# A change to a kernel

A Trainium2 kernel in raw Bass. Each change is traced through the code before it is run; then its result is given, and at the end why.

## The inputs

From the reference program:

~~~python
kernel_name = 'mk_adaln_attn_ffn_d1_seqx_r8_e28fe4'
~~~

The reference program's inputs, by name, type and shape:

~~~text
x: float32 [8, 128, 512]
itok_B_3_7: int32 [8]
itok_B_0_23: int32 [8]
L0_cond_weight: float32 [8, 512, 512]
L0_attn_wq: float32 [512, 512]
L0_attn_wk: float32 [128, 512]
L0_attn_wv: float32 [128, 512]
L0_attn_wo: float32 [512, 512]
L0_cond2_W: float32 [512, 512]
L0_cond2_b: float32 [512]
L0_cond2_lora_As: float32 [32, 512, 16]
L0_cond2_lora_Bs: float32 [32, 16, 512]
L0_ffn_gate_q: int32 [1376, 512]
L0_ffn_gate_scale: float32 [1376]
L0_ffn_gate_A: float32 [512, 32]
L0_ffn_gate_B: float32 [32, 1376]
L0_ffn_up_q: int32 [1376, 512]
L0_ffn_up_scale: float32 [1376]
L0_ffn_up_A: float32 [512, 32]
L0_ffn_up_B: float32 [32, 1376]
L0_ffn_down_q: int32 [512, 1376]
L0_ffn_down_scale: float32 [512]
L0_ffn_down_A: float32 [1376, 32]
L0_ffn_down_B: float32 [32, 512]
~~~

## The kernel

This version passes the check below. Parts that the changes do not touch are left out, as marked.

~~~python
from contextlib import ExitStack
import concourse.bass as bass
from concourse import mybir
ALU = mybir.AluOpType
ACT = mybir.ActivationFunctionType
AX_X = mybir.AxisListType.X
F32 = mybir.dt.float32
F32R = mybir.dt.float32r
BF16 = mybir.dt.bfloat16
I32 = mybir.dt.int32
P = 128
H = 512
KB = H // P
B, S = 8, 128
HALVES = 2
NB = B // HALVES
T = NB * S
NH, NKV, HD = 32, 8, 16
GROUPS = NH // NKV
PAIRS = NKV // 2
QK_SCALE = HD ** -0.5
ADAPTERS, SLOTS, R2 = 8, 32, 16
R = 32
I_TILES = 11
IP = I_TILES * P
PROJ = 6
Q_ZERO, Q_STEP, LR_SCALE, LORA_SCALE = 7.5, 0.005, 0.02, 2.0
D_CHUNKS = (I_TILES + 1) // 2
W_CHUNKS = I_TILES + D_CHUNKS
U_CHUNKS = W_CHUNKS - I_TILES % 2
PROJ_BANK = (4, 5, 6, 7, 0, 2)
ROT = 1 + GROUPS
S_BANK = (4, 5, 3)
ST_BANK = (6, 7)
LATE = D_CHUNKS - 3
ORDER = [x for s in range(8 * NB) for x in [("scores", s)] + ([("max", s // 8 - 1)] if s > 8 and s % 8 == 1 else [])]
ORDER.append(("max", NB - 1))
LEAD = 14
ON = NB - 1 + GROUPS
ST_ORDER = [0, 2, 4, 6, 1, 3, 5, 7]
MASKED = -1e30
REC = 0
EVACUATE_AT = 4
SHIFT_AT = 6
RECIPROCALS_AT = (25, 26, 27, 28, 32, 33, 34, 35)
VALUES_AT = (0, 2)
WARM = (8, 12, 12, 3, 2, 10)
def adaln_attn_ffn(nc, xT, ids, cond_w, proj_w, wo_w, c2_w, c2_b, c2_A, c2_B, gu_q, dn_q, scales,
                   gA, uA, gB, uB, dA, dB, rope_tab, causal, eye, key_rows, head_cols, out):
    with ExitStack() as ctx:
        def sb(name, shape, dt):
            return ctx.enter_context(nc.sbuf_tensor(name, shape, dt))
        def sem(name):
            return ctx.enter_context(nc.semaphore(name))
        bank = [ctx.enter_context(nc.psum_tensor(f"bank{k}", [P, T], F32)) for k in range(8)]
        projw = sb("projw", [P, 2, KB, PROJ * P], F32R)
        wow = sb("wow", [P, 2, KB, H], F32R)
        guA = sb("guA", [P, 2, KB, 4, R], F32R)
        guB = sb("guB", [P, 2, IP], F32R)
        dnA = sb("dnA", [P, I_TILES, 4, R], F32R)
        dnB = sb("dnB", [P, H], F32R)
        headsel = sb("headsel", [NH, NKV, P], F32R)
        rope = sb("rope", [P, 2, S], F32)
        maskq = sb("maskq", [P, NB * S], BF16)
        eyef = sb("eyef", [P, P], F32)
        eyeb = sb("eyeb", [P, P], BF16)
        keyrow = sb("keyrow", [P, 4], F32)
        headcol = sb("headcol", [NH, GROUPS], F32)
        headrow = sb("headrow", [NH, NKV], F32)
        ones2 = sb("ones2", [P, 2, 32], F32)
        scale = sb("scale", [P, 2 * I_TILES + KB], F32)
        bias2 = sb("bias2", [P, KB], F32)
        ids_sb = sb("ids_sb", [1, 2 * B], I32)
        xres = sb("xres", [P, KB, T], F32)
        with nc.sbuf_tensor("qlm0", [P, GROUPS, T], F32R) as qlm0:
            pass
        stage = sb("stage", [P, 4, 1024], F32)
        wf = sb("wf", [P, 2, 1024], F32R)
        vpad = sb("vpad", [P, NB, NKV, 32], F32)
        slots = sb("slots", [P, 8, T], F32)
        nrm = sb("nrm", [P, 2, T], F32)
        pv = sb("pv", [P, T], F32)
        khi = sb("khi", [P, 2, T], F32R)
        mx = sb("mx", [P, 2, NKV, GROUPS], F32)
        loraA = sb("loraA", [P, NB, KB, R2], F32)
        loraB = sb("loraB", [P, H], F32)
        lorah = sb("lorah", [P, T], F32)
        xc = sb("xc", [P, 2, KB, T], F32R)
        with nc.sbuf_tensor("rawp", [P, KB, PROJ * P], F32) as raw_proj:
            pass
        arena = sb("arena", [P, 3 * 4096], F32R)
        att = xc
        qhh = arena[:, 0:4096].rearrange("p (t j n) -> p t j n", t=2, j=GROUPS)
        x1 = arena[:, 0:4096].rearrange("p (a k n) -> p a k n", a=2, k=KB)
        khl = arena[:, 4096:8192].rearrange("p (g n) -> p g n", g=NKV)
        ksel = arena[:, 8192:12288].rearrange("p (g n) -> p g n", g=NKV)
# ... lines 97 to 109 left out
        U_SLOT = (2, 3, 6, 7)
        R_SLOT = (2, 4, 5, 6, 7)
        kdup = (slots[:, 3, :], nrm[:, 1, :])
        qlm = (qlm0[:, :, :], wf[:, :, :].rearrange("p a n -> p (a n)").rearrange("p (j n) -> p j n", j=GROUPS))
        def hid(n, part):
            if n < 4:
                return xcf[:, 1024 * n + 512 * part:1024 * n + 512 * part + 512]
            at = (1024 * (n - 4) if n < 8 else 8192 + 1024 * (n - 8)) + 512 * part
            return arena[:, at:at + 512]
        def f(ap):
            return ap.bitcast(F32)
        def wi(m):
            return (m + 2) % 4
        wi_uses = [len([m for m in range(W_CHUNKS) if wi(m) == s]) for s in range(4)]
        def wait_convert(eng, i, m):
            s = wi(m)
            eng.wait_ge(s_wi[s], 16 * (i * wi_uses[s] + m // 4 + 1))
            if 2 <= m < I_TILES + 2:
                eng.wait_ge(s_gu, i * I_TILES + m - 1)
            elif m >= I_TILES + 2:
                eng.wait_ge(s_dn, i * D_CHUNKS + m - I_TILES - 1)
        s_wi = [sem(f"s_wi{n}") for n in range(4)]
        s_gu = sem("s_gu")
        s_dn = sem("s_dn")
        s_wc = [sem(f"s_wc{n}") for n in range(NB)]
        s_x = [sem(f"s_xin{n}") for n in range(NB)]
        s_ids = sem("s_ids")
        s_rawp = [sem(f"s_rawp{n}") for n in range(KB)]
        s_condb = sem("s_condb")
        s_w2raw = sem("s_w2raw")
        s_raw = [sem(f"s_raw{n}") for n in range(4)]
        s_c2 = sem("s_c2")
        s_zeros = sem("s_zeros")
        s_la = sem("s_la")
        s_lb = sem("s_lb")
        s_reshi = sem("s_reshi")
        s_reslo = sem("s_reslo")
        s_w2lo = sem("s_w2lo")
        s_w2hi = sem("s_w2hi")
        s_wf = sem("s_wf")
        s_wfu = sem("s_wfu")
        s_hlo = sem("s_hlo")
        s_t = sem("s_t")
        s_y = sem("s_y")
        s_out = [sem(f"s_out{n}") for n in range(HALVES)]
        s_const = sem("s_const")
        s_projhi = sem("s_projhi")
        s_cond = sem("s_cond")
        s_xchi = sem("s_xchi")
        s_rope = sem("s_rope")
        s_kdup = [sem(f"s_kdup{n}") for n in range(2)]
        s_km = sem("s_km")
        s_sel = sem("s_sel")
        s_ksel = [sem(f"s_ksel{n}") for n in range(2)]
        s_ksin = sem("s_ksin")
        s_krope = sem("s_krope")
        s_projlo = sem("s_projlo")
        s_qhi = sem("s_qhi")
        s_proj = sem("s_proj")
        s_vT = sem("s_vT")
        s_on = sem("s_on")
        s_ahi = sem("s_ahi")
        s_ST = sem("s_ST")
        s_pused = sem("s_pused")
        s_exp = sem("s_exp")
        s_x1 = sem("s_x1")
        s_x1hi = sem("s_x1hi")
        s_xbhi = sem("s_xbhi")
        s_g = sem("s_g")
        s_th = sem("s_th")
        s_h = sem("s_h")
        s_hhi = sem("s_hhi")
        s_h1 = sem("s_h1")
        s_tgu = sem("s_tgu")
        s_sw = sem("s_sw")
        s_sin = sem("s_sin")
        s_cos = sem("s_cos")
        s_alo = sem("s_alo")
        s_p = sem("s_p")
        s_x1lo = sem("s_x1lo")
        s_init = sem("s_init")
        s_headrow = sem("s_headrow")
        s_xclo = sem("s_xclo")
        s_khi = sem("s_khi")
        s_klo = sem("s_klo")
        s_qlo = sem("s_qlo")
        s_S = sem("s_S")
        s_max = sem("s_max")
        s_mT = sem("s_mT")
        s_shift = sem("s_shift")
        s_shift2 = sem("s_shift2")
        s_pv = sem("s_pv")
        s_rec = sem("s_rec")
        s_vtr = sem("s_vtr")
        s_v = sem("s_v")
        s_wo = sem("s_wo")
        s_lh = sem("s_lh")
        s_lhs = sem("s_lhs")
        s_xblo = sem("s_xblo")
        s_zp = sem("s_zp")
        s_zhi = sem("s_zhi")
        s_z = sem("s_z")
        s_u = sem("s_u")
        s_dl = sem("s_dl")
        s_dno = sem("s_dno")
        block = ctx.enter_context(nc.Block())
        @block.sync
        def _(sp):
            def load_adapter(i, b):
                a = sp.value_load(ids_sb[0:1, i * NB + b:i * NB + b + 1], min_val=0, max_val=ADAPTERS - 1)
                sp.dma_start(adapter[b], cond_w[bass.ds(a, 1)].rearrange("a p n -> p (a n)")).then_inc(s_wc[b], 16)
            def load_x(i):
                for b in range(NB):
                    sp.dma_start(xres[:, :, S * b:S * b + S], xT[i, :, :, S * b:S * b + S]).then_inc(s_x[b], 16)
# ... lines 224 to 226 left out
            for i in range(HALVES):
# ... lines 228 to 249 left out
                def load_w2():
                    sp.wait_ge(s_ST, (i + 1) * 8 * NB)
                    sp.dma_start(stage_flat[:, 0:2048], c2_w).then_inc(s_w2raw, 16)
# ... lines 253 to 264 left out
                for m in range(W_CHUNKS):
# ... lines 266 to 271 left out
                    else:
                        sp.wait_ge(s_wf, i * W_CHUNKS + m - 3)
                        sp.wait_ge(s_wfu, i * U_CHUNKS + m - 3)
                    n = 512 if m == W_CHUNKS - 1 and I_TILES % 2 else 1024
                    src = gu_q[m] if m < I_TILES else dn_q[m - I_TILES, :, 0:n]
                    sp.dma_start(stage[:, s, 0:n].bitcast(I32), src).then_inc(s_wi[s], 16)
# ... lines 278 to 295 left out
        def _(act):
            for dst, src in ((rope[:, :, :], rope_tab), (maskq[:, :], causal), (eyef[:, :], eye),
                             (keyrow[:, :], key_rows), (headcol[:, :], head_cols), (scale[:, :], scales),
                             (bias2[:, :], c2_b)):
                act.dma_start(dst, src).then_inc(s_const, 16)
            def project_hi(k):
                act.wait_ge(s_rawp[k], 16)
                nc.scalar.activation(projw[:, 0, k, :], raw_proj[:, k, :], ACT.Copy).then_inc(s_projhi, 1)
            def resident_hi(r):
                act.wait_ge(s_raw[r], 16 if r == 0 else 32)
                if r == 0:
                    nc.scalar.activation(wow[:, 0, :, :], raw_wo, ACT.Copy).then_inc(s_reshi, 1)
                elif r == 1:
                    nc.scalar.activation(guB[:, 0, :], raw_B, ACT.Copy).then_inc(s_reshi, 1)
                    nc.scalar.activation(dnB[:, :], raw_dB, ACT.Copy).then_inc(s_reshi, 1)
                elif r == 2:
                    nc.scalar.activation(guB[:, 1, :], raw_B, ACT.Copy).then_inc(s_reshi, 1)
                    for c in (0, 1, 3):
                        nc.scalar.activation(dnA[:, :, c, :], raw_dA, ACT.Copy).then_inc(s_reshi, 1)
                else:
                    nc.scalar.activation(guA[:, :, :, :, :], raw_guA, ACT.Copy).then_inc(s_reshi, 1)
            for i in range(HALVES):
                if i == 0:
                    project_hi(0)
                for k in range(KB):
                    act.wait_ge(s_cond, i * KB + k + 1)
                    nc.scalar.activation(xc[:, 0, k, :], bank[k][:, :], ACT.Copy).then_inc(s_xchi, 1)
                if i == 0:
                    for k in range(1, KB):
                        project_hi(k)
                    act.wait_ge(s_const, 16 * 7)
                def k_hi(t):
                    act.wait_ge(s_kdup[t], 32 * (i + 1))
                    nc.scalar.activation(khi[64:128, t, :], kdup[t][64:128, :], ACT.Copy).then_inc(s_khi, 1)
                def k_masked(t):
                    act.wait_ge(s_klo, i * 2 + t + 1)
                    for g in range(4):
                        nc.scalar.activation(khl[:, 4 * t + g, :], kdup[t], ACT.Copy,
                                             scale=keyrow[:, g:g + 1]).then_inc(s_km, 1)
                def q_hi(j):
                    act.wait_ge(s_rope, i * GROUPS + j + 1)
                    if i == 0 and j == 0:
                        act.wait_ge(s_projlo, KB)
                    for t in range(2):
                        for r in (t, 1 - t):
                            nc.scalar.activation(qhh[64 * r:64 * r + 64, t, j, :], slots[64 * t:64 * t + 64, 4 + j, :],
                                                 ACT.Copy).then_inc(s_qhi, 1)
                k_hi(0)
                k_hi(1)
                k_masked(0)
                q_hi(0)
                k_masked(1)
                act.wait_ge(s_proj, i * PROJ + PROJ)
                nc.scalar.activation(nrm[:, 0, :], bank[PROJ_BANK[-1]][:, :], ACT.Copy).then_inc(s_vT, 1)
                for j in range(1, GROUPS):
                    q_hi(j)
                def copy_shift(b):
                    act.wait_ge(s_shift, i * NB + b + 1)
                    nc.scalar.activation(qlm[1][64:64 + NH, :, S * b:S * b + S],
                                         f(qlm[0][64:64 + NH, :, S * b:S * b + S]), ACT.Copy).then_inc(s_shift2, 1)
                def evacuate(b):
                    act.wait_ge(s_pused, i * 8 + 2 * b + 2)
                    if b:
                        act.wait_ge(s_on, i * ON + b)
                    nc.scalar.activation(pv[:, :], bank[0][:, :], ACT.Copy).then_inc(s_pv, 1)
                def attention_hi(b):
                    act.wait_ge(s_on, i * ON + b + 1)
                    nc.scalar.activation(att[:, 0, :, S * b:S * b + S],
                                         nrm[:, b % 2, :].rearrange("p (j n) -> p j n", j=GROUPS),
                                         ACT.Copy).then_inc(s_ahi, 1)
                copy_shift(0)
                for b in range(NB):
                    for n in range(NKV):
                        if b and n == EVACUATE_AT:
                            evacuate(b - 1)
                        act.wait_ge(s_ST, i * 32 + 8 * b + n + 1)
                        if b:
                            act.wait_ge(s_pused, i * 8 + 2 * b - (1 if n < 4 else 0))
                        nc.scalar.activation(slots[:, n, :], bank[ST_BANK[n % 2]][:, :], ACT.Exp,
                                             scale=QK_SCALE).then_inc(s_exp, 1)
                        if n == SHIFT_AT and b + 1 < NB:
                            copy_shift(b + 1)
                    if b:
                        attention_hi(b - 1)
                    if i == 0 and b < 3:
                        resident_hi(b)
                b = NB - 1
                for j in range(GROUPS):
                    act.wait_ge(s_on, i * ON + b + j + 1)
                    nc.scalar.activation(att[:, 0, j, S * b:S * b + S], nrm[:, b % 2, S * j:S * j + S],
                                         ACT.Copy).then_inc(s_ahi, 1)
                act.wait_ge(s_w2raw, i * 16 + 16)
                for k in range(KB):
                    nc.scalar.activation(w2[:, 0, k, :], raw_w2[:, k, :], ACT.Copy).then_inc(s_w2hi, 1)
                for k in range(KB):
                    act.wait_ge(s_x1, i * KB + k + 1)
                    nc.scalar.activation(x1[:, 0, k, :], xres[:, k, :], ACT.Copy).then_inc(s_x1hi, 1)
                if i == 0:
                    resident_hi(3)
                def convert(m):
                    if m == W_CHUNKS - 1 and I_TILES % 2:
                        return
                    wait_convert(act, i, m)
                    nc.scalar.activation(wf[:, m % 2, 512:1024], stage[:, wi(m), 512:1024].bitcast(I32), ACT.Copy,
                                         bias=-Q_ZERO).then_inc(s_wfu, 1)
                for k in range(KB):
                    act.wait_ge(s_c2, i * KB + k + 1)
                    nc.scalar.activation(xb[:, 0, k, :], bank[k][:, :], ACT.Identity,
                                         bias=bias2[:, k:k + 1]).then_inc(s_xbhi, 1)
                convert(0)
                convert(1)
                def tanh(n):
                    act.wait_ge(s_g, i * I_TILES + n + 1)
                    nc.scalar.activation(slots[:, 4 + n % 2, :], slots[:, n % 2, :], ACT.Tanh,
                                         scale=0.5).then_inc(s_th, 1)
                def hidden_hi(n):
                    act.wait_ge(s_h, i * I_TILES + n + 1)
                    nc.scalar.activation(hid(n, 0), slots[:, U_SLOT[n % 4], :], ACT.Copy).then_inc(s_hhi, 1)
                for n in range(I_TILES):
                    gate, up = bank[4 * (n % 2)], bank[4 * (n % 2) + 1]
                    convert(n + 2)
                    act.wait_ge(s_gu, i * I_TILES + n + 1)
                    if n >= 2:
                        act.wait_ge(s_h1, i * I_TILES + n - 1)
                    nc.scalar.activation(slots[:, n % 2, :], gate[:, :], ACT.Copy,
                                         scale=scale[:, n:n + 1]).then_inc(s_tgu, 1)
                    if n >= 4:
                        act.wait_ge(s_hlo, i * I_TILES + n - 3)
                    nc.scalar.activation(slots[:, U_SLOT[n % 4], :], up[:, :], ACT.Copy,
                                         scale=scale[:, I_TILES + n:I_TILES + n + 1]).then_inc(s_tgu, 1)
                    if n >= 1:
                        tanh(n - 1)
                    if n >= 2:
                        hidden_hi(n - 2)
                tanh(I_TILES - 1)
                hidden_hi(I_TILES - 2)
                hidden_hi(I_TILES - 1)
                for m in range(I_TILES + 2, W_CHUNKS):
                    convert(m)
        @block.gpsimd
        def _(pool):
            nc.gpsimd.memset(vpad[:, :, :, :], 0.0).then_inc(s_zeros, 1)
            nc.gpsimd.memset(ones2[:, :, :], 0.0).then_inc(s_zeros, 1)
            nc.gpsimd.memset(lorah[:, :], 0.0).then_inc(s_zeros, 1)
            nc.gpsimd.memset(loraB[:, :], 0.0).then_inc(s_zeros, 1)
            pool.wait_ge(s_zeros, 4)
            nc.gpsimd.memset(ones2[:, 0, 0:16], 1.0).then_inc(s_zeros, 1)
            nc.gpsimd.memset(ones2[:, 1, 16:32], 1.0).then_inc(s_zeros, 1)
            pool.wait_ge(s_const, 16 * 7)
            def resident_lo(r):
                sub = nc.gpsimd.tensor_tensor
                pool.wait_ge(s_reshi, (1, 3, 7, 8)[r])
                if r == 0:
                    sub(wow[:, 1, :, :], raw_wo, f(wow[:, 0, :, :]), ALU.subtract).then_inc(s_reslo, 1)
                elif r == 1:
                    pool.wait_ge(s_alo, 1)
                    sub(guB[96:128, 0, :], raw_B[96:128], f(guB[96:128, 0, :]), ALU.subtract).then_inc(s_reslo, 1)
                    sub(dnB[96:128, :], raw_dB[96:128], f(dnB[96:128, :]), ALU.subtract).then_inc(s_reslo, 1)
                    pool.wait_ge(s_reslo, 3)
                elif r == 2:
                    pool.wait_ge(s_alo, 2)
                    sub(guB[96:128, 1, :], raw_B[96:128], f(guB[96:128, 1, :]), ALU.subtract).then_inc(s_reslo, 1)
                    pool.wait_ge(s_reslo, 4)
                    sub(dnA[:, :, 2, :], raw_dA, f(dnA[:, :, 0, :]), ALU.subtract).then_inc(s_reslo, 1)
                else:
                    sub(guA[:, :, :, 2, :], raw_guA[:, :, :, 2, :], f(guA[:, :, :, 0, :]), ALU.subtract).then_inc(s_reslo, 1)
            for i in range(HALVES):
                def rotate(t):
                    x, sw = slots[:, R_SLOT[t], :], slots[:, t % 2, :]
                    pool.wait_ge(s_sw, i * ROT + t + 1)
                    sw3 = sw.rearrange("p (b n) -> p b n", b=NB)
                    sin = rope[:, 1:2, :].broadcast_to([P, NB, S])
                    nc.gpsimd.tensor_tensor(sw3, sw3, sin, ALU.mult).then_inc(s_sin, 1)
                    pool.wait_ge(s_sin, i * GROUPS + t)
                    pool.wait_ge(s_cos, i * ROT + t + 1)
                    nc.gpsimd.tensor_tensor(x, x, sw, ALU.add).then_inc(s_rope, 1)
                pool.wait_ge(s_init, 3)
                if i:
                    pool.wait_ge(s_dno, i * KB)
                for b in range(NB):
                    pool.dma_start(ksel[64:64 + NH, :, S * b:S * b + S], headsel[:, :, :]).then_inc(s_sel, 16)
                for t in range(1, ROT):
                    rotate(t)
                for t in range(2):
                    pool.wait_ge(s_km, i * 8 + 4 * t + 4)
                    pool.dma_start(ksel[0:64, 4 * t:4 * t + 4, :], khl[0:64, 4 * t:4 * t + 4, :]).then_inc(s_ksel[t], 16)
                def normalise(b):
                    pool.wait_ge(s_pv, i * (NB - 1) + b + 1)
                    pool.wait_ge(s_rec, i * 16 + 4 * b + 4)
                    nc.gpsimd.tensor_tensor(nrm[:, b % 2, :], pv[:, :], nrm[:, b % 2, :], ALU.mult).then_inc(s_on, 1)
                def attention_lo(b):
                    pool.wait_ge(s_ahi, i * ON + b + 1)
                    nc.gpsimd.tensor_tensor(att[:, 1, :, S * b:S * b + S],
                                            nrm[:, b % 2, :].rearrange("p (j n) -> p j n", j=GROUPS),
                                            f(att[:, 0, :, S * b:S * b + S]), ALU.subtract).then_inc(s_alo, 1)
                for b in range(NB):
                    for n in range(NKV):
                        if b and n == EVACUATE_AT + 1:
                            normalise(b - 1)
                        pool.wait_ge(s_exp, i * 32 + 8 * b + n + 1)
                        p = slots[:, n, :].rearrange("p (j q) -> p j q", j=GROUPS)
                        nc.gpsimd.affine_select(out=p, in_=p, compare_op=ALU.is_ge, fill=0.0, base=0,
                                                pattern=[[0, GROUPS], [1, S]],
                                                channel_multiplier=-1).then_inc(s_p, 1)
                    if b:
                        attention_lo(b - 1)
                    if i == 0 and b < 3:
                        resident_lo(b)
                b = NB - 1
                for j in range(GROUPS):
                    pool.wait_ge(s_ahi, i * ON + b + j + 1)
                    nc.gpsimd.tensor_tensor(att[:, 1, j, S * b:S * b + S], nrm[:, b % 2, S * j:S * j + S],
                                            f(att[:, 0, j, S * b:S * b + S]), ALU.subtract).then_inc(s_alo, 1)
                for k in range(KB):
                    pool.wait_ge(s_w2hi, i * KB + k + 1)
                    nc.gpsimd.tensor_tensor(w2[:, 1, k, :], raw_w2[:, k, :], f(w2[:, 0, k, :]),
                                            ALU.subtract).then_inc(s_w2lo, 1)
                for k in range(KB):
                    pool.wait_ge(s_x1hi, i * KB + k + 1)
                    nc.gpsimd.tensor_tensor(x1[:, 1, k, :], xres[:, k, :], f(x1[:, 0, k, :]),
                                            ALU.subtract).then_inc(s_x1lo, 1)
                if i == 0:
                    resident_lo(3)
                for n in range(I_TILES):
                    pool.wait_ge(s_hhi, i * I_TILES + n + 1)
                    nc.gpsimd.tensor_tensor(hid(n, 1), slots[:, U_SLOT[n % 4], :], f(hid(n, 0)),
                                            ALU.subtract).then_inc(s_hlo, 1)
        @block.vector
        def _(dve):
            dve.wait_ge(s_const, 16 * 7)
            nc.vector.tensor_scalar(scale[:, :], scale[:, :], Q_STEP, None, ALU.mult).then_inc(s_init, 1)
            nc.vector.tensor_copy(eyeb[:, :], eyef[:, :]).then_inc(s_init, 1)
            nc.vector.tensor_reduce(headrow[:, :], eyef[0:NH, 0:NH].rearrange("h (g j) -> h g j", j=GROUPS),
                                    AX_X, ALU.max).then_inc(s_headrow, 1)
            dve.wait_ge(s_headrow, 1)
            nc.vector.tensor_copy(headsel[:, :, :], headrow[:, :].rearrange("h (g o) -> h g o", o=1)
                                  .broadcast_to([NH, NKV, P])).then_inc(s_init, 1)
            def project_lo(k):
                dve.wait_ge(s_projhi, k + 1)
                nc.vector.tensor_tensor(projw[:, 1, k, :], raw_proj[:, k, :], f(projw[:, 0, k, :]),
                                        ALU.subtract).then_inc(s_projlo, 1)
            for i in range(HALVES):
                if i == 0:
                    project_lo(0)
                for k in range(KB):
                    dve.wait_ge(s_xchi, i * KB + k + 1)
                    nc.vector.tensor_tensor(xc[:, 1, k, :], bank[k][:, :], f(xc[:, 0, k, :]),
                                            ALU.subtract).then_inc(s_xclo, 1)
                if i == 0:
                    for k in range(1, KB):
                        project_lo(k)
                def rotate(t):
                    ps = bank[PROJ_BANK[t]]
                    dve.wait_ge(s_proj, i * PROJ + t + 1)
                    if t == 2:
                        dve.wait_ge(s_krope, i + 1)
                    if t >= 3:
                        dve.wait_ge(s_rope, i * GROUPS + t - 2)
                    nc.vector.stream_shuffle(slots[:, t % 2, :], ps[:, :],
                                             [16 * (p // 16) + (p + 8) % 16 for p in range(32)]).then_inc(s_sw, 1)
                    cos = rope[:, 0:1, :].broadcast_to([P, NB, S])
                    nc.vector.tensor_tensor(slots[:, R_SLOT[t], :].rearrange("p (b n) -> p b n", b=NB),
                                            ps[:, :].rearrange("p (b n) -> p b n", b=NB), cos,
                                            ALU.mult).then_inc(s_cos, 1)
                def rotate_k():
                    x, sw = slots[:, R_SLOT[0], :], slots[:, 0, :]
                    sw3 = sw.rearrange("p (b n) -> p b n", b=NB)
                    dve.wait_ge(s_sw, i * ROT + 1)
                    nc.vector.tensor_tensor(sw3, sw3, rope[:, 1:2, :].broadcast_to([P, NB, S]),
                                            ALU.mult).then_inc(s_ksin, 1)
                    dve.wait_ge(s_ksin, i + 1)
                    dve.wait_ge(s_cos, i * ROT + 1)
                    nc.vector.tensor_tensor(x, x, sw, ALU.add).then_inc(s_krope, 1)
                def k_lo(t):
                    dve.wait_ge(s_khi, i * 2 + t + 1)
                    nc.vector.tensor_tensor(kdup[t][64:128, :], kdup[t][64:128, :], f(khi[64:128, t, :]),
                                            ALU.subtract).then_inc(s_klo, 1)
                def q_lo(j):
                    dve.wait_ge(s_qhi, i * 16 + 4 * j + 3)
                    for t in range(2):
                        nc.vector.tensor_tensor(qlm[t][0:64, j, :], slots[64 * t:64 * t + 64, 4 + j, :],
                                                f(qhh[64 * t:64 * t + 64, t, j, :]), ALU.subtract).then_inc(s_qlo, 1)
                def maxima(s):
                    b, j, t = s // 8, s % 8 // 2, s % 2
                    at = S_BANK[ORDER.index(("scores", s)) % 3]
                    dve.wait_ge(s_S, i * 32 + s + 1)
                    nc.vector.tensor_reduce(mx[:, b % 2, 4 * t:4 * t + 4, j],
                                            bank[at][:, :].rearrange("p (g k) -> p g k", g=4),
                                            AX_X, ALU.max).then_inc(s_max, 1)
                def store_shift(b):
                    dve.wait_ge(s_mT, i * NB + b + 1)
                    at = S_BANK[ORDER.index(("max", b)) % 3]
                    mt = bank[at][0:NH, 0:S].rearrange("h (o q) -> h o q", o=1).broadcast_to([NH, GROUPS, S])
                    sel = headcol[:, :].rearrange("h (j o) -> h j o", o=1).broadcast_to([NH, GROUPS, S])
                    nc.vector.tensor_tensor(qlm[0][64:64 + NH, :, S * b:S * b + S], mt, sel,
                                            ALU.mult).then_inc(s_shift, 1)
                def reciprocal(b, j):
                    if j == 0:
                        dve.wait_ge(s_pused, i * 8 + 2 * b + 2)
                        if b >= 2:
                            dve.wait_ge(s_alo, i * ON + b - 1)
                    nc.vector.reciprocal(nrm[:, b % 2, S * j:S * j + S], bank[1 + b % 2][:, S * j:S * j + S]).then_inc(s_rec, 1)
                rotate(0)
                rotate_k()
                rotate(1)
                rotate(2)
                k_lo(0)
                k_lo(1)
                rotate(3)
                rotate(4)
                def read(n):
                    kind, at = ORDER[n]
                    (maxima if kind == "scores" else store_shift)(at)
                q_lo(0)
                read(0)
                read(1)
                q_lo(1)
                read(2)
                read(3)
                q_lo(2)
                for n in range(4, 8):
                    read(n)
                q_lo(3)
                for n in range(8, 11):
                    read(n)
                dve.wait_ge(s_vtr, i + 1)
                vt = bank[1][:, :].rearrange("p (b m c d) -> p b m c d", b=NB, m=PAIRS, c=2)
                vp = vpad[:, :, :, :].rearrange("p b (m c) n -> p b m c n", c=2)
                for c in range(2):
                    nc.vector.tensor_copy(vp[:, :, :, c, 16 * c:16 * c + 16], vt[:, :, :, c, :]).then_inc(s_v, 1)
                todo = [(b, j) for b in range(NB - 1) for j in range(GROUPS)]
                for n in range(11, len(ORDER)):
                    read(n)
                    if n in RECIPROCALS_AT:
                        reciprocal(*todo.pop(0))
                for b, j in todo:
                    reciprocal(b, j)
                b = NB - 1
                for j in range(GROUPS):
                    reciprocal(b, j)
                    dve.wait_ge(s_rec, i * 16 + 4 * b + j + 1)
                    nc.vector.tensor_tensor(nrm[:, b % 2, S * j:S * j + S], bank[0][:, S * j:S * j + S],
                                            nrm[:, b % 2, S * j:S * j + S], ALU.mult).then_inc(s_on, 1)
                for k in range(KB):
                    dve.wait_ge(s_wo, i * KB + k + 1)
                    nc.vector.tensor_tensor(xres[:, k, :], bank[4 + k][:, :], xres[:, k, :],
                                            ALU.add).then_inc(s_x1, 1)
                for b in range(NB):
                    dve.wait_ge(s_lh, i * NB + b + 1)
                    nc.vector.tensor_scalar(lorah[32 * b:32 * b + R2, S * b:S * b + S],
                                            bank[4][32 * b:32 * b + R2, 0:S], LORA_SCALE, None,
                                            ALU.mult).then_inc(s_lhs, 1)
                for k in range(KB):
                    dve.wait_ge(s_xbhi, i * KB + k + 1)
                    nc.vector.scalar_tensor_tensor(out=xb[:, 1, k, :], in0=bank[k][:, :], scalar=bias2[:, k:k + 1],
                                                   in1=f(xb[:, 0, k, :]), op0=ALU.add,
                                                   op1=ALU.subtract).then_inc(s_xblo, 1)
                def low_rank(k, w, ps):
                    dve.wait_ge(s_zp, i * 3 + k + 1)
                    nc.vector.tensor_copy(z[:, w, :], ps[:, :]).then_inc(s_zhi, 1)
                    dve.wait_ge(s_zhi, i * 3 + k + 1)
                    nc.vector.tensor_tensor(z[R:2 * R, w, :], ps[R:2 * R, :], f(z[R:2 * R, w, :]),
                                            ALU.subtract).then_inc(s_z, 1)
                def convert(m):
                    wait_convert(dve, i, m)
                    nc.vector.tensor_scalar(wf[:, m % 2, 0:512], stage[:, wi(m), 0:512].bitcast(I32), -Q_ZERO, None,
                                            ALU.add).then_inc(s_wf, 1)
                def hidden(n):
                    g, u, th = slots[:, n % 2, :], slots[:, U_SLOT[n % 4], :], slots[:, 4 + n % 2, :]
                    dve.wait_ge(s_th, i * I_TILES + n + 1)
                    nc.vector.scalar_tensor_tensor(out=th, in0=th, scalar=1.0, in1=g, op0=ALU.add,
                                                   op1=ALU.mult).then_inc(s_h1, 1)
                    dve.wait_ge(s_h1, i * I_TILES + n + 1)
                    dve.wait_ge(s_u, i * I_TILES + n + 1)
                    nc.vector.scalar_tensor_tensor(out=u, in0=th, scalar=0.5, in1=u, op0=ALU.mult,
                                                   op1=ALU.mult).then_inc(s_h, 1)
                convert(0)
                convert(1)
                low_rank(0, 0, bank[5])
                low_rank(1, 1, bank[6])
                for n in range(I_TILES):
                    gl, ul = bank[4 * (n % 2) + 2], bank[4 * (n % 2) + 3]
                    g, u = slots[:, n % 2, :], slots[:, U_SLOT[n % 4], :]
                    convert(n + 2)
                    dve.wait_ge(s_tgu, i * 2 * I_TILES + 2 * n + 1)
                    nc.vector.scalar_tensor_tensor(out=g, in0=gl[:, :], scalar=LR_SCALE, in1=g, op0=ALU.mult,
                                                   op1=ALU.add).then_inc(s_g, 1)
                    dve.wait_ge(s_tgu, i * 2 * I_TILES + 2 * n + 2)
                    nc.vector.scalar_tensor_tensor(out=u, in0=ul[:, :], scalar=LR_SCALE, in1=u, op0=ALU.mult,
                                                   op1=ALU.add).then_inc(s_u, 1)
                    if n:
                        hidden(n - 1)
                hidden(I_TILES - 1)
                for m in range(I_TILES + 2, LATE + I_TILES + 1):
                    convert(m)
# ... lines 691 to 693 left out
                for k in range(KB):
                    dve.wait_ge(s_dl, i * KB + k + 1)
                    nc.vector.scalar_tensor_tensor(out=slots[:, k, :], in0=bank[k][:, :], scalar=LR_SCALE,
                                                   in1=xres[:, k, :], op0=ALU.mult, op1=ALU.add).then_inc(s_t, 1)
                for k in range(KB):
                    dve.wait_ge(s_t, i * KB + k + 1)
                    dve.wait_ge(s_dno, i * KB + k + 1)
                    nc.vector.scalar_tensor_tensor(out=slots[:, k, :], in0=bank[4 + k][:, :],
                                                   scalar=scale[:, 2 * I_TILES + k:2 * I_TILES + k + 1],
                                                   in1=slots[:, k, :], op0=ALU.mult, op1=ALU.add).then_inc(s_y, 1)
        @block.tensor
        def _(pe):
            mm = nc.tensor.matmul
            def split3(ps, whi, wlo, xhi, xlo, start, stop):
                mm(ps, whi, xhi, start=start, stop=False)
                mm(ps, whi, xlo, start=False, stop=False)
                return mm(ps, wlo, xhi, start=False, stop=stop)
            def keep_warm(n, k):
                for _ in range(n):
                    mm(bank[k][:, :], eyeb[:, :], maskq[:, :], start=True, stop=True)
            pe.wait_ge(s_init, 3)
            keep_warm(WARM[0], 0)
            for i in range(HALVES):
# ... lines 717 to 731 left out
                def project(t, k):
                    last = split3(bank[PROJ_BANK[t]][:, :], projw[:, 0, k, P * t:P * t + P],
                                  projw[:, 1, k, P * t:P * t + P], xc[:, 0, k, :], xc[:, 1, k, :],
                                  k == 0, k == KB - 1)
                    if k == KB - 1:
                        last.then_inc(s_proj, 1)
# ... lines 738 to 745 left out
                def bank_read(n):
                    if n >= 3:
                        kind, at = ORDER[n - 3]
                        if kind == "scores":
                            pe.wait_ge(s_max, i * 32 + at + 1)
                        else:
                            pe.wait_ge(s_shift, i * NB + at + 1)
                    elif n == 0:
                        pe.wait_ge(s_cos, i * ROT + 2)
                def scores(s):
                    b, j, t = s // 8, s % 8 // 2, s % 2
                    n = ORDER.index(("scores", s))
                    ps = bank[S_BANK[n % 3]]
                    if b == 0:
                        pe.wait_ge(s_km, i * 8 + 4 * t + 4)
                        pe.wait_ge(s_qhi, i * 16 + 4 * j + 2 * t + 2)
                    bank_read(n)
                    mm(ps[:, :], eyeb[:, :], maskq[:, :], start=True, stop=False)
                    mm(ps[:, :], qhh[:, t, j, S * b:S * b + S], khl[:, 4 * t:4 * t + 4, S * b:S * b + S],
                       start=False, stop=True).then_inc(s_S, 1)
                def turn_max(b):
                    n = ORDER.index(("max", b))
                    bank_read(n)
                    pe.wait_ge(s_max, i * 32 + 8 * b + 8)
                    nc.tensor.transpose(bank[S_BANK[n % 3]][0:NH, 0:S],
                                        mx[:, b % 2, :, :].rearrange("p g j -> p (g j)"),
                                        eyef[:, :]).then_inc(s_mT, 1)
                def scores_turned(s):
# ... lines 774 to 779 left out
                    if s % 8 == 0:
                        pe.wait_ge(s_shift, i * NB + b + 1)
                    if g // 4 and ST_ORDER.index(4) == s % 8:
                        pe.wait_ge(s_shift2, i * NB + b + 1)
                    if s >= 2:
# ... lines 785 to 789 left out
                def values(b, c):
                    if b == 0:
                        pe.wait_ge(s_v, i * 2 + 2)
                    if c == 0 and b:
                        pe.wait_ge(s_pv, i * (NB - 1) + b)
                    if c == 0 and b > 1:
                        pe.wait_ge(s_rec, i * 16 + 4 * b - 4)
                    pe.wait_ge(s_p, i * 32 + 8 * b + 4 * c + 4)
                    for m in range(PAIRS):
                        mm(bank[0][32 * m:32 * m + 32, :], vpad[:, b, 2 * m + c, :], slots[:, 4 * c + m, :],
# ... lines 800 to 814 left out
                for b in range(NB):
                    last = nc.tensor.transpose(bank[1][:, S * b:S * b + S], nrm[:, 0, S * b:S * b + S], eyef[:, :])
                last.then_inc(s_vtr, 1)
                scores(6)
                scores(7)
                keep_warm(WARM[4], 0)
                def issue(n):
                    kind, at = ORDER[n]
                    (scores if kind == "scores" else turn_max)(at)
# ... lines 824 to 826 left out
                for s in range(8 * NB):
# ... lines 828 to 832 left out
                    for c in range(2):
                        if b and n == VALUES_AT[c]:
                            values(b - 1, c)
                for c in range(2):
                    values(NB - 1, c)
                keep_warm(WARM[5], 3)
                if i == 0:
                    pe.wait_ge(s_reslo, 1)
                for j in range(GROUPS):
                    pe.wait_ge(s_alo, i * ON + NB + j)
                    for o in range(KB):
                        last = split3(bank[4 + o][:, :], wow[:, 0, j, P * o:P * o + P], wow[:, 1, j, P * o:P * o + P],
                                      att[:, 0, j, :], att[:, 1, j, :], j == 0, j == GROUPS - 1)
                        if j == GROUPS - 1:
                            last.then_inc(s_wo, 1)
                for k in range(KB):
# ... lines 849 to 919 left out
def kernel(**inputs):
# ... lines 921 to 925 left out
    def blocks(w):
        return w.reshape(-1, P, w.shape[1]).transpose(1, 0, 2).reshape(P, -1)
    def pad(w, axis):
        n = IP - w.shape[axis]
        return np.pad(w, [(0, n if d == axis else 0) for d in range(w.ndim)])
# ... lines 931 to 933 left out
    arrays["cond_w"] = a["L0_cond_weight"].transpose(0, 2, 1).reshape(ADAPTERS, KB, P, H).transpose(
        0, 2, 1, 3).reshape(ADAPTERS, P, KB * H)
    wq = a["L0_attn_wq"].reshape(NKV, GROUPS, HD, H)
    rows = [a["L0_attn_wk"]]
    rows += [wq[:, j].reshape(P, H) for j in range(GROUPS)] + [a["L0_attn_wv"]]
    arrays["proj_w"] = blocks(np.concatenate(rows).T)
    wo = a["L0_attn_wo"].T.reshape(NKV, GROUPS, HD, H).transpose(1, 0, 2, 3).reshape(H, H)
    arrays["wo_w"] = blocks(wo)
    arrays["c2_w"] = blocks(a["L0_cond2_W"].T)
# ... lines 943 to 953 left out
    arrays["gA"] = blocks(np.tile(a["L0_ffn_gate_A"], (1, 4)))
    arrays["uA"] = blocks(np.tile(a["L0_ffn_up_A"], (1, 4)))
    arrays["gB"] = np.tile(pad(a["L0_ffn_gate_B"], 1), (4, 1))
    arrays["uB"] = np.tile(pad(a["L0_ffn_up_B"], 1), (4, 1))
    arrays["dA"] = blocks(pad(a["L0_ffn_down_A"], 0))
    arrays["dB"] = np.tile(a["L0_ffn_down_B"], (4, 1))
# ... lines 960 to 962 left out
    arrays["rope_tab"] = np.tile(np.stack([np.cos(angle), np.sin(angle) * sign], 1), (P // HD, 1, 1)).astype(np.float32)
    q, k = np.arange(S)[:, None], np.arange(S)[None, :]
    arrays["causal"] = np.tile(np.where(k <= q, 0.0, MASKED), (1, NB)).astype(ml_dtypes.bfloat16)
    arrays["eye"] = np.eye(P, dtype=np.float32)
    arrays["key_rows"] = (np.arange(P)[:, None] % 64 // HD == np.arange(4)).astype(np.float32)
    arrays["head_cols"] = -(np.arange(NH)[:, None] % GROUPS == np.arange(GROUPS)).astype(np.float32)
    nc = bacc.Bacc("TRN2", target_bir_lowering=False, num_devices=1)
    aps, ins = {}, {}
    for name, v in arrays.items():
        v = np.ascontiguousarray(v)
        ins[f"in_{name}_dram"] = v
        aps[name] = nc.dram_tensor(f"in_{name}_dram", v.shape, mybir.dt.from_np(v.dtype), kind="ExternalInput").ap()
    out = nc.dram_tensor("out_0_dram", (HALVES, P, KB, T), F32, kind="ExternalOutput").ap()
# ... lines 976 to 980 left out
~~~

## The check

Each version is built for the chip and then run in the instruction-level simulator with its race detector on. The run must end, and the outputs must be finite and agree with the reference within bounds. A version can fail by a data race, a semaphore race, a deadlock, NaN or inf, wrong values, a read of memory that it has not written, or a refusal by the build. The simulator fills memory that was never written with NaN and refuses most reads of bytes that still belong to an earlier tile. The race detector takes semaphore waits and drains, with what follows from them, as order. Queue order serves between TensorE's matmuls and transposes, except in the row-tile case below; on another engine it does not order a compute instruction's write after an earlier compute instruction's read, whatever the distance. It also counts as data races, when nothing orders them, two engines on one PSUM bank and 32-partition quadrant, reads included; two matmuls from different row tiles of one tiling mode into one bank and quadrant; and two Pool instructions in which different Q7 cores both read or both write the same 16 partitions, the cores being counted from each operand's start partition. A wait on an engine's compute instruction covers its earlier compute instructions. Most reads of SBUF or PSUM bytes last written under another tensor's name are refused, padding included.

## Change 1, to the kernel above

~~~diff
--- before.py
+++ after.py
@@ -41,6 +41,8 @@
 MASKED = -1e30
 REC = 0
 EVACUATE_AT = 4
+NORMALISE_AT = 1
+SPLIT_AT = 2
 SHIFT_AT = 6
 RECIPROCALS_AT = (25, 26, 27, 28, 32, 33, 34, 35)
 VALUES_AT = (0, 2)
@@ -368,6 +370,8 @@
                     for n in range(NKV):
                         if b and n == EVACUATE_AT:
                             evacuate(b - 1)
+                        if b > 1 and n == SPLIT_AT:
+                            attention_hi(b - 2)
                         act.wait_ge(s_ST, i * 32 + 8 * b + n + 1)
                         if b:
                             act.wait_ge(s_pused, i * 8 + 2 * b - (1 if n < 4 else 0))
@@ -375,10 +379,9 @@
                                              scale=QK_SCALE).then_inc(s_exp, 1)
                         if n == SHIFT_AT and b + 1 < NB:
                             copy_shift(b + 1)
-                    if b:
-                        attention_hi(b - 1)
                     if i == 0 and b < 3:
                         resident_hi(b)
+                attention_hi(NB - 2)
                 b = NB - 1
                 for j in range(GROUPS):
                     act.wait_ge(s_on, i * ON + b + j + 1)
@@ -448,12 +451,12 @@
                 if r == 0:
                     sub(wow[:, 1, :, :], raw_wo, f(wow[:, 0, :, :]), ALU.subtract).then_inc(s_reslo, 1)
                 elif r == 1:
-                    pool.wait_ge(s_alo, 1)
+                    pool.wait_ge(s_p, 16)
                     sub(guB[96:128, 0, :], raw_B[96:128], f(guB[96:128, 0, :]), ALU.subtract).then_inc(s_reslo, 1)
                     sub(dnB[96:128, :], raw_dB[96:128], f(dnB[96:128, :]), ALU.subtract).then_inc(s_reslo, 1)
                     pool.wait_ge(s_reslo, 3)
                 elif r == 2:
-                    pool.wait_ge(s_alo, 2)
+                    pool.wait_ge(s_p, 24)
                     sub(guB[96:128, 1, :], raw_B[96:128], f(guB[96:128, 1, :]), ALU.subtract).then_inc(s_reslo, 1)
                     pool.wait_ge(s_reslo, 4)
                     sub(dnA[:, :, 2, :], raw_dA, f(dnA[:, :, 0, :]), ALU.subtract).then_inc(s_reslo, 1)
@@ -490,17 +493,19 @@
                                             f(att[:, 0, :, S * b:S * b + S]), ALU.subtract).then_inc(s_alo, 1)
                 for b in range(NB):
                     for n in range(NKV):
-                        if b and n == EVACUATE_AT + 1:
-                            normalise(b - 1)
+                        if b > 1 and n == NORMALISE_AT:
+                            normalise(b - 2)
+                        if b > 1 and n == SPLIT_AT + 1:
+                            attention_lo(b - 2)
                         pool.wait_ge(s_exp, i * 32 + 8 * b + n + 1)
                         p = slots[:, n, :].rearrange("p (j q) -> p j q", j=GROUPS)
                         nc.gpsimd.affine_select(out=p, in_=p, compare_op=ALU.is_ge, fill=0.0, base=0,
                                                 pattern=[[0, GROUPS], [1, S]],
                                                 channel_multiplier=-1).then_inc(s_p, 1)
-                    if b:
-                        attention_lo(b - 1)
                     if i == 0 and b < 3:
                         resident_lo(b)
+                normalise(NB - 2)
+                attention_lo(NB - 2)
                 b = NB - 1
                 for j in range(GROUPS):
                     pool.wait_ge(s_ahi, i * ON + b + j + 1)
~~~

### Trace

1. Hunks in order.
- Constants: `NORMALISE_AT = 1`, `SPLIT_AT = 2`.
- ACT block loop: adds `attention_hi(b - 2)` at n == 2 for b > 1 (reads `nrm`, writes `att` half 0, waits `s_on`, increments `s_ahi`).
- ACT: removes `attention_hi(b - 1)` from the block's end; adds `attention_hi(NB - 2)` after the loop.
- Pool `resident_lo`: `s_alo` waits 1 and 2 become `s_p` waits 16 and 24.
- Pool block loop: `normalise(b - 1)` at n == 5 becomes `normalise(b - 2)` at n == 1 (`pv`, `nrm`, `s_pv`, `s_rec`, `s_on`); `attention_lo(b - 2)` moves to n == 3 (`s_ahi`, `s_alo`).
- Pool: end-of-block `attention_lo(b - 1)` goes; `normalise(NB - 2)` and `attention_lo(NB - 2)` follow the loop.

2. Call counts per half, NB = 4. ACT `attention_hi`: b = 2 gives 0, b = 3 gives 1, after the loop 2. Pool `normalise` and `attention_lo`: 0, 1, 2 likewise. Then the last block adds four each to `s_ahi` and `s_alo`, and DVE adds four to `s_on`. ON = 4 - 1 + 4 = 7, so all totals per half agree with the bases `i * ON`.

3. Can Pool and ACT block each other for ever? Block 2: Pool at n = 1 needs `s_pv` 1 (`evacuate(0)`, ACT block 1, n = 4) and `s_rec` 4. ACT at n = 2 waits `s_on` 1, which that normalise gives without needing exp(2,1). Pool at n = 3 waits `s_ahi` 1, given before ACT's exp(2,2). ACT at n = 4, `evacuate(1)`, waits `s_on` 1 and `s_pused` 4. Block 3 repeats this with 2 in place of 1. After the loop ACT waits `s_on` 3, and Pool's `normalise(2)` needs `s_pv` 3 (`evacuate(2)`, block 3) and `s_rec` 12. No cycle between the two.

4. Does DVE or PE close a cycle? ORDER has 36 entries; `max 2` is index 28. Reciprocals of b = 0 follow reads 25 to 28, those of b = 1 follow 32 to 35, and the four of b = 2 come after the loop. `reciprocal(2, 0)` waits `s_pused` 6 and `s_alo` 1; the latter is given in Pool block 2 at n = 3. `values(2,0)` needs `s_pv` 2 and `s_rec` 4; `values(3,0)` needs `s_pv` 3 and `s_rec` 8. Each comes from an earlier block. How far PE runs ahead in issuing ORDER is partly left out, so only the printed waits are judged; they show no cycle.

5. Is `pv` overwritten too early? `evacuate(b)` keeps `act.wait_ge(s_on, i * ON + b)`. For `evacuate(2)` that is 2, which means `normalise(0)` and `normalise(1)` are complete. The reader is `normalise(b-1)`, so `pv` is covered in this place.

6. Is `nrm` overwritten too early? `reciprocal(2, 0)` overwrites `nrm[0]` and waits `s_alo` 1, meaning `attention_lo(0)`, which itself waited for `attention_hi(0)`. `reciprocal(3, 0)` overwrites `nrm[1]` after `s_alo` 2. The half-0 readers are done through the same chain.

7. The Q7-core question for `resident_lo`. `guB[96:128]` operands start at partition 96, so different cores may touch partitions that earlier Pool work touched; the Trainium skill's GPSIMD page says consecutive Pool instructions are not a barrier between cores. For r = 1, b = 1: selects done are 2 * 8 = 16, so `s_p` 16 names the select just issued and covers its predecessors. For r = 2: `s_p` 24 likewise, `attention_lo(0)` included. The following `s_reslo` waits 3 and 4 stay. Closed. The DMAs that feed `raw_*` are left out.

8. Who increments `s_on`? Two engines: Pool's `normalise(b)` with `.then_inc(s_on, 1)`, and DVE's last-block multiply, also `.then_inc(s_on, 1)`. ACT's waits count on Pool's three arriving first: `attention_hi(2)` waits 3 (half 0), and the loop over j waits 4 to 7. Is Pool's third still ordered before DVE's first?

9. In the old code `normalise(2)` stood in Pool block 3 before the selects n = 5 to 7. `values(3,1)` waits `s_p` 4 + 24 + 4 = 32, and a wait on an engine's compute instruction covers its earlier compute instructions. DVE's `reciprocal(3,0)` waits `s_pused` 8. So normalise(2) preceded every DVE increment.

10. In the new code `normalise(NB - 2)` comes after select 32. Trace DVE's path: `reciprocal(3, 0)` waits `s_pused` 8, which follows `s_p` 32 and `s_pv` 3, and `s_alo` 2, which is `attention_lo(1)`. Then `s_rec` 13, its own. None of these lies at or after `normalise(2)`. `evacuate(2)` waited only `s_on` 2. Then the multiply raises `s_on`. Nothing printed orders it against Pool's third increment; part of `values` is left out, and its printed waits do not name `s_on` or `s_alo` 3.

11. Effect: `s_on` stands at 2. Either Pool's normalise(2) or DVE's j = 0 multiply can make it 3, and ACT's `attention_hi(2)` waiting for 3 could be released by DVE's, while `nrm[0]` has not been multiplied. In step 3 the wait of 3 was taken as normalise(2)'s; that is corrected here: it can be met by either. The DVE wait on `s_rec` and the Pool's on `s_rec` 12 are both released by DVE alone, and leave the two instructions parallel. In likely timing Pool may well finish first, with PE's last value matmuls in between, yet no wait guarantees it.

12. Remaining users: PE waits `s_alo` at `i * ON + NB + j`, i.e. 4 to 7, all from Pool in order, so `attention_lo(2)` is covered. `s_ahi` comes only from ACT and `s_alo` only from Pool; neither has a second source.

13. Weighing. No deadlock or bad operand appears. The fault is on `s_on`: unordered increments from Pool and DVE meeting one wait. The data hazard on `nrm[0]` follows from the same ambiguity, so the semaphore race ranks first, being structural in both halves. Forecast: a semaphore race on `s_on` between `normalise(2)` and the DVE multiply of the last block.

Verdict before the run: it fails with a semaphore race (chance of passing: 8 in 100).

### Result

The version failed with a semaphore race.

~~~text
SemaphoreRace: DVE (I-1618) increments semaphore 157:s_on from 3 to 4 and is not ordered after Activation (I-634)'s wait for it >= 3, which can be met by Pool (I-1254) (incremented it to 3) and also by this update: on hardware the wait may pass after either.
~~~

## Trying a fix

Step 11 found this fault: DVE (I-1618) is the last block's multiply, Pool (I-1254) is `normalise(NB - 2)`, and Activation (I-634) is `attention_hi(NB - 2)` waiting for 3. The repair must order DVE's first increment of `s_on` after Pool's third; the later waits 4 to 6 need the same.

~~~diff
--- before.py
+++ after.py
@@ -640,4 +640,6 @@
                     reciprocal(b, j)
                     dve.wait_ge(s_rec, i * 16 + 4 * b + j + 1)
+                    if j == 0:
+                        dve.wait_ge(s_on, i * ON + NB - 1)
                     nc.vector.tensor_tensor(nrm[:, b % 2, S * j:S * j + S], bank[0][:, S * j:S * j + S],
                                             nrm[:, b % 2, S * j:S * j + S], ALU.mult).then_inc(s_on, 1)
~~~

Before DVE's first increment only Pool's three can bring `s_on` to `i * ON + 3`, so the multiply now follows `normalise(2)` in both halves. The totals per half stay at seven. The new risk is a deadlock, but `normalise(2)` needs `s_pv` 3 and `s_rec` 12, and DVE gives the latter before this wait. Pool's later `attention_lo(2)` is not waited for. A hidden fault in left-out lines remains possible, though unlikely. Chance of passing: 90 in 100.

The patched version passed the check.

The run confirms that the added wait removes the race on `s_on` with no deadlock; it was not run on a chip. The patch cures the fault. It gives up the overlap of `normalise(2)` with the last block's first multiply, which share no data. Calling `normalise(NB - 2)` in block 3 before its last select should also serve, at the price of taking back part of the move. The order that the try says the repair must make is needed only while both engines raise `s_on`: a semaphore of its own for DVE's multiplies would need no such order. The call before block 3's last select was not run.

## Why change 1 failed

For a wait for at least a count, an increment that it did not count must be ordered after the wait or after the increments that it counted; this rule of the race detector decides the case. Before the change, the select that `values` awaited stood behind `normalise(2)` in Pool's queue. Chip: the Trainium skill's overview page says engines run in parallel and meet only through semaphores, so a DVE-first order would let ACT copy reciprocals not yet multiplied by `pv`. Harm is possible there; not run.

The trace in hindsight. The forecast's cause is the real one, and steps 9 to 11 decided it. Step 3's reading of the wait was corrected in step 11. Steps 9 and 10 leaned on left-out lines of `values` for where `s_pused` is raised; only step 10 marked that, and in part. Step 11's remark that Pool "may well finish first" was a guess on timing; the failing run shows Pool reaching 3 first, which does not settle the chip. The doubts about deadlock, `pv` and `resident_lo` are settled for the simulator by the patched version, which leaves those lines and the order of the calls as they are and passes through both halves.

To carry over. When an instruction is moved later and its semaphore is also incremented by another engine, recheck, for each wait for at least a count on it, that every increment which the wait does not count still comes, directly or through a chain, after that wait or after the increments that it counts.
